# A change to a kernel

A Trainium2 kernel in raw Bass. Each change is traced through the code before it is run; then its result is given, and at the end why.

## The inputs

From the reference program:

~~~python
kernel_name = 'mk_gps_d2_gnn_r32_340c74'
~~~

The reference program's inputs, by name, type and shape:

~~~text
x: float32 [3125, 256]
src: int32 [50000]
dst: int32 [50000]
edge_attr_2: float32 [50000, 2]
edge_weight: float32 [50000]
L0_gnn_weight: float32 [256, 256]
L0_gnn_bias: float32 [256]
L0_mix_t: float32 [4]
L0_mix_w_qkv: float32 [256, 384]
L0_mix_mem_kv: float32 [2, 4, 32, 4]
L0_mix_w_out: float32 [128, 256]
L0_mix_b_out: float32 [256]
L0_mix_g_out: float32 [256]
L0_mix_g_pre: float32 [256]
L0_ffn_Wr: float32 [256, 8]
L0_ffn_W1s: float32 [256, 1024]
L0_ffn_b1s: float32 [1024]
L0_ffn_W2s: float32 [1024, 256]
L0_ffn_b2s: float32 [256]
L0_ffn_W1p: float32 [8, 256, 1024]
L0_ffn_b1p: float32 [8, 1024]
L0_ffn_W2p: float32 [8, 1024, 256]
L0_ffn_b2p: float32 [8, 256]
L1_gnn_W_forward: float32 [64, 256]
L1_gnn_W_reverse: float32 [64, 256]
L1_gnn_attn_forward: float32 [1, 4, 64]
L1_mix_Wqkv: float32 [1536, 256]
L1_mix_Wout: float32 [256, 512]
L1_mix_bout: float32 [256]
L1_ffn_W_gat: float32 [256, 16]
L1_ffn_att_src: float32 [4, 4]
L1_ffn_att_dst: float32 [4, 4]
L1_ffn_b_gat: float32 [16]
L1_ffn_ln_gamma: float32 [16]
L1_ffn_ln_beta: float32 [16]
L1_ffn_W1: float32 [4, 256, 512]
L1_ffn_b1: float32 [4, 512]
L1_ffn_W2: float32 [4, 512, 256]
L1_ffn_b2: float32 [4, 256]
L1_ffn_edge_index: int32 [2, 32768]
~~~

## The kernel

This version passes the check below. Parts that the changes do not touch are left out, as marked.

~~~python
import math
from contextlib import ExitStack
import concourse.bass as bass
from concourse import mybir
F32 = mybir.dt.float32
I32 = mybir.dt.int32
BF16 = mybir.dt.bfloat16
ALU = mybir.AluOpType
ACT = mybir.ActivationFunctionType
AX = mybir.AxisListType
ds = bass.ds
P = 128
D = 256
N = 3125
T = -(-N // P)
LAST = N - (T - 1) * P
NP = T * P
KD = D // P
GROUP = 256
# ... lines 20 to 23 left out
EDGES = 50000
# ... lines 25 to 30 left out
    def __init__(self, eng, sem):
        self.eng, self.sem, self.n = eng, sem, 0
    def then(self, ins, extra=0):
        ins.then_inc(self.sem, 1)
        self.n += 1
        self.eng.wait_ge(self.sem, self.n + extra)
class Core:
    def __init__(self, nc, inputs, out):
        self.nc, self.a, self.out = nc, inputs, out
        self.kept = []
        self.spent = []
    def sb(self, ctx, name, shape, dt=F32):
        return ctx.enter_context(self.nc.sbuf_tensor(name, shape, dt))
    def sem(self, ctx, name):
        if any(ctx is k for k in self.kept):
            return ctx.enter_context(self.nc.semaphore(name))
        self.spent.append(self.nc.alloc_semaphore(name=name))
        return self.spent[-1]
# ... lines 49 to 64 left out
    c.bank = ctx.enter_context(nc.psum_tensor("banks", [P, 8, 512], F32))
    c.met = c.sem(ctx, "met")
    c.row_norm = c.sb(ctx, "row_norm", [P, T])
    c.X = c.sb(ctx, "x", [P, T, D])
    c.XT = c.sb(ctx, "xT", [P, T * 260])
    c.xT = c.XT[:, 0:KD * NP].rearrange("p (k n) -> p k n", k=KD)
    c.ident = c.sb(ctx, "ident", [P, P])
    c.before = c.sb(ctx, "before", [P, P])
    c.ones = c.sb(ctx, "ones", [P, 512])
    c.iota = c.sb(ctx, "iota", [P, 512])
    c.part = c.sb(ctx, "part", [P, 1])
# ... lines 76 to 115 left out
class Edges:
    def __init__(self, c, name, count, key, val, payload, ctx, group=GROUP, width=4, rounds=False, head=0):
        self.name, self.key, self.val, self.payload = name, key, val, payload
        self.slot, self.count, self.width = None, count, width
        self.per = key.shape[1]
        self.spare = P * self.per - count
        self.group = group
        self.body_groups = RING * P // group
        self.tiles = slot_tiles(self.count, group)
        self.groups = self.tiles * P // group
        self.head = head
        self.slots = c.nc.dram_tensor(f"slots_{name}", [P * self.tiles + self.per, width], F32, kind="Internal").ap()
        self.group_tile = c.sb(ctx, f"group_tile_{name}", [1, self.groups], I32)
        self.last_round = c.sb(ctx, f"last_round_{name}", [P, T]) if rounds else None
        self.filled = c.sem(ctx, f"slots_filled_{name}")
        self.ranked = c.sem(ctx, f"ranked_{name}")
    def hold_records(self, c, ctx):
        self.rows = c.sb(ctx, f"slot_row_{self.name}", [P, self.per], I32)
        self.rec = c.sb(ctx, f"rec_{self.name}", [P, self.per, self.width])
class Ranking:
    def __init__(self, c, ctx, e, bank):
        J = e.per
        self.c, self.e, self.ps = c, e, bank
        self.key = c.sb(ctx, f"key_{e.name}", [P, J], I32)
        self.val = c.sb(ctx, f"val_{e.name}", [P, J], I32)
        self.hi_i = c.sb(ctx, f"hi_i_{e.name}", [P, J], I32)
        self.hi = c.sb(ctx, f"hi_{e.name}", [P, J])
        self.words = e.payload.shape[1] // J
        self.pay = c.sb(ctx, f"pay_{e.name}", [P, J * self.words])
        self.one_hot = c.sb(ctx, f"in_tile_{e.name}", [P, 2, J])
        self.seen = c.sb(ctx, f"seen_{e.name}", [P, 2, J])
        self.reached = c.sb(ctx, f"reached_{e.name}", [P, T])
        self.pos = c.sb(ctx, f"pos_{e.name}", [P, J])
        self.posf = c.sb(ctx, f"posf_{e.name}", [P, J])
        self.cnt = c.sb(ctx, f"cnt_{e.name}", [P, T])
        self.num_i = c.sb(ctx, f"num_i_{e.name}", [P, T], I32)
        self.num = c.sb(ctx, f"num_{e.name}", [P, T])
        self.upto = c.sb(ctx, f"upto_{e.name}", [P, T])
        self.first = c.sb(ctx, f"first_{e.name}", [P, T])
        self.own = c.sb(ctx, f"upto_own_{e.name}", [T, T])
        self.own_upto = c.sb(ctx, f"upto_column_{e.name}", [T, 1])
        self.past = c.sb(ctx, f"past_tile_{e.name}", [T, e.groups])
        self.fill = c.sb(ctx, f"fill_{e.name}", [P, e.tiles, e.width])
        self.key_in = c.sem(ctx, f"targets_loaded_{e.name}")
        self.loaded = c.sem(ctx, f"edges_loaded_{e.name}")
        self.step = c.sem(ctx, f"rank_step_{e.name}")
        self.counted = c.sem(ctx, f"counted_{e.name}")
        self.summed = c.sem(ctx, f"count_summed_{e.name}")
        self.empty = c.sem(ctx, f"empty_slots_{e.name}")
        self.past_ready = c.sem(ctx, f"past_ready_{e.name}")
        self.past_summed = c.sem(ctx, f"past_summed_{e.name}")
    def load(self, sp):
        e = self.e
        sp.dma_start(self.key[:], e.key).then_inc(self.key_in, 16)
        sp.dma_start(self.val[:], e.val).then_inc(self.loaded, 16)
        sp.dma_start(self.pay[:], e.payload).then_inc(self.loaded, 16)
        sp.wait_ge(self.empty, 1)
        sp.dma_start(e.slots[0:P * e.tiles, :].rearrange("(p t) w -> p (t w)", p=P),
                     self.fill[:].rearrange("p t w -> p (t w)")).then_inc(e.filled, 16)
        sp.wait_ge(e.filled, 16)
# ... lines 176 to 185 left out
        self.ch = Chain(dve, self.step)
        ch = self.ch
# ... lines 188 to 207 left out
        e, ch, words = self.e, self.ch, self.words
# ... lines 209 to 222 left out
    def find(self, dve, buckets, lo, hi, start, keep=False):
        c, ch, cols = self.c, self.ch, slice(lo, hi)
        dve.wait_ge(self.step, ch.n)
        at = ch.n
# ... lines 227 to 251 left out
        ch.n = at + 2 * w
    def rows(self, dve, lo, hi):
        c, e, ch, cols = self.c, self.e, self.ch, slice(lo, hi)
# ... lines 255 to 269 left out
        c, e, ch = self.c, self.e, self.ch
# ... lines 271 to 282 left out
    r, met = Ranking(c, ctx, e, c.bank[:, 0, :]), c.met
# ... lines 284 to 311 left out
    def __init__(self, c, name, key, val, ctx):
        self.name, self.key, self.val = name, key, val
        self.per = key.shape[1]
        self.count = P * self.per
        self.starts = c.nc.dram_tensor(f"starts_{name}", [self.count + NP, START_W], F32, kind="Internal").ap()
        self.states = c.nc.dram_tensor(f"states_{name}", [self.count + P, STATE_W], F32, kind="Internal").ap()
        self.idx = c.sb(ctx, f"source_{name}", [P, self.per], I32)
        self.start_at = c.sb(ctx, f"start_at_{name}", [P, T], I32)
        self.end_at = c.sb(ctx, f"end_at_{name}", [P, T], I32)
        self.from_row = c.sb(ctx, f"from_row_{name}", [P, T])
# ... lines 322 to 326 left out
def sort_stage(c, block, ctx, e, met_n):
    J = e.per
    batches = J // BATCH
    PER_STRIPE = STRIPE // BATCH
    LOOK = 512 // (2 * T)
# ... lines 332 to 352 left out
    upto = c.sb(ctx, "tile_upto", [P, T])
    node = c.sb(ctx, "node_work", [P, 5, T])
    node_i = c.sb(ctx, "node_work_i", [P, 2, T], I32)
    loaded, step, consts, gapped = (c.sem(ctx, f"sort_{k}") for k in ("loaded", "step", "consts", "gapped"))
# ... lines 357 to 361 left out
    met = c.met
# ... lines 363 to 465 left out
    def _(dve):
        ch = Chain(dve, step)
# ... lines 468 to 520 left out
        total = c.bank[:, 5, 0:T]
# ... lines 522 to 530 left out
        full, last, wide, one = (node[:, k, :] for k in range(4))
# ... lines 532 to 551 left out
        for g in range(looks):
            lo, hi = g * LOOK, min(J, (g + 1) * LOOK)
# ... lines 554 to 577 left out
class Placing:
    def __init__(self, c, ctx, e, bank):
        self.e, self.bank = e, bank
        self.iota16 = c.sb(ctx, "iota16", [P, e.per], BF16)
        self.apart = c.sb(ctx, "lanes_apart", [P, 2, BATCH, P], BF16)
        self.lane_hot = c.sb(ctx, "lane_one_hot", [P, 2, BATCH, VALUE_PARTS, P], BF16)
        self.col_hot = c.sb(ctx, "column_one_hot", [P, 2, BATCH, e.per], BF16)
# ... lines 585 to 601 left out
    def lanes(self, act, b):
# ... lines 603 to 610 left out
        for k in range(BATCH):
            j = b * BATCH + k
            for q in range(VALUE_PARTS):
                op = act.activation(self.lane_hot[:, b % 2, k, q, :], self.apart[:, b % 2, k, :], ACT.Relu,
                                    bias=e.value[:, q, j:j + 1], scale=e.minus[:, q, j:j + 1])
# ... lines 616 to 632 left out
def scatter_records(c, block, ctx, e, begin=0, end=None):
    end = e.per if end is None else end
    turns = c.sem(ctx, f"scatter_turns_{e.name}_{begin}")
    moved = [c.sem(ctx, f"records_moved_{e.name}_{begin}_{h}") for h in range(2)]
    @block.gpsimd
    def _(pool):
        pool.wait_ge(e.ranked, 1)
        pool.wait_ge(e.filled, 16)
        for j in range(begin, end):
            h, turn = (j - begin) % RING // HALF, (j - begin) // RING
            if e.head and j == e.head:
                pool.wait_ge(e.ranked, 2)
                pool.sem_inc(turns, 1)
            if turn and (j - begin) % HALF == 0:
                pool.wait_ge(moved[h], 16 * HALF * turn)
                pool.sem_inc(turns, 1)
            pool.indirect_dma_start(e.slots, bass.IndirectOffsetOnAxis(e.rows[:, j:j + 1], 0), e.rec[:, j, :], None)\
                .then_inc(moved[h], 16)
            breathe(c, pool)
        for h in range(2):
            pool.wait_ge(moved[h], 16 * sum((j - begin) % RING // HALF == h for j in range(begin, end)))
def norm_stage(c, block, ctx, name, met_n, first, rows=None):
    X = c.X
    stats = c.sb(ctx, f"stats_{name}", [P, T, 6])
    mv = c.sb(ctx, f"mean_var_{name}", [P, T, 2])
    var = c.sb(ctx, f"var_{name}", [P, T])
    rstd = c.sb(ctx, f"rstd_{name}", [P, T])
    scale = c.sb(ctx, f"scale_{name}", [P, T])
    gain = c.sb(ctx, f"gain_{name}", [P, T])
# ... lines 662 to 668 stand in the diff
    root_ready = c.sem(ctx, f"root_ready_{name}")
    normed = c.sem(ctx, f"normed_{name}")
    turned = c.sem(ctx, f"turned_{name}")
    copied = c.sem(ctx, f"turned_copied_{name}")
    kept = c.sem(ctx, f"residual_kept_{name}")
    met = c.met
    @block.vector
    def _(dve):
        ch = Chain(dve, step)
# ... lines 678 to 681 left out
        for t in range(T):
            dve.bn_aggr(mv[:, t, :], stats[:, t, :]).then_inc(step, 1)
# ... lines 684 to 689 left out
        if first:
# ... lines 691 to 697 left out
            ch.then(dve.reciprocal(scale[:], sd[:]))
            ch.then(dve.tensor_tensor(scale[:], scale[:], rstd[:], ALU.mult))
            ch.then(dve.tensor_scalar(gain[:], rstd[:], 1.0, None, ALU.add))
            ch.then(dve.tensor_tensor(shift[:], rstd[:], mv[:, :, 0], ALU.mult))
        else:
            ch.then(dve.tensor_copy(scale[:], rstd[:]))
        def residual(t):
            dve.wait_ge(normed, t + 1)
# ... lines 706 to 718 stand in the diff
        if first:
            residual(T - 1)
        meet(dve, met, met_n)
    @block.tensor
    def _(pe):
        for t in range(T):
            k = t % ring
            pe.wait_ge(normed, t + 1)
# ... lines 727 to 733 stand in the diff
    def _(act):
        act.wait_ge(var_ready, 1)
        act.activation(sd[:], var[:], ACT.Sqrt).then_inc(root_ready, 1)
# ... lines 737 to 739 left out
        for t in range(T):
            act.wait_ge(turned, t + 1)
            act.copy(c.xT[:, :, t * P:(t + 1) * P], ps[t % ring][:, :, :]).then_inc(copied, 1)
# ... lines 743 to 748 left out
def mix0_stage(c, block, ctx, met_n):
# ... lines 750 to 774 left out
    step = c.sem(ctx, "mix0_step")
# ... lines 776 to 781 left out
    top_ready, top_t, diag_ready, top_bc = (c.sem(ctx, f"k_top_{s}") for s in ("ready", "t", "diag", "bc"))
    k_shift, k_exp, q_shift, q_exp = (c.sem(ctx, s) for s in ("k_shifted", "k_exped", "q_shifted", "q_exped"))
    ctx_ready, ctx_out, mat_ready, mat_out = (c.sem(ctx, s) for s in ("ctx_ready", "ctx_out", "mat_ready", "mat_out"))
    q_ready, q_turned, q_copied, y_ready, y_out = \
        (c.sem(ctx, s) for s in ("q_ready", "q_turned", "q_copied", "y0_ready", "y0_out"))
    ss_ready, ss_root = c.sem(ctx, "ss_ready"), c.sem(ctx, "ss_root")
    met = c.met
    q, k, v = (qkv[:, :, i * HID0:(i + 1) * HID0] for i in range(3))
    @block.sync
    def _(sp):
# ... lines 792 to 795 left out
        for i, name in enumerate(("b_out0", "g_out0", "gnn0_b")):
            sp.dma_start(row[:, i, :], a[name].partition_broadcast(P)).then_inc(in_w, 16)
# ... lines 798 to 807 left out
    def _(pe):
# ... lines 809 to 823 left out
        pe.transpose(c.bank[:, 4, 0:P], k_top[:], c.ident[:]).then_inc(top_t, 1)
        pe.wait_ge(diag_ready, 1)
        pe.matmul(c.bank[:, 5, 0:HID0], c.ones[:, 0:P], k_diag[:], start=True, stop=True).then_inc(top_bc, 1)
# ... lines 827 to 865 left out
    def _(dve):
        ch = Chain(dve, step)
# ... lines 868 to 915 left out
        with dve.Fori(0, T) as t:
            flat = lambda b: b[:, ds(t, 1), :].rearrange("p a d -> p (a d)")
# ... lines 918 to 925 left out
        e.slot = c.sb(ctx, f"slot_{e.name}", [P, e.tiles, e.width])
# ... lines 927 to 938 left out
    at = HALF * h
# ... lines 940 to 957 left out
def sum0_stage(c, block, ctx, e, placing, ranking):
# ... lines 959 to 962 left out
    step = c.sem(ctx, "sources_unpacked")
# ... lines 964 to 1002 left out
    def _(dve):
        ch = Chain(dve, step)
# ... lines 1005 to 1050 left out
        ranking.rows(dve, 0, other.per)
        ranking.tiles(dve)
        placing.unpack(dve, ch)
CHUNK_TILES = 5
CHUNK = CHUNK_TILES * P
# ... lines 1056 to 1061 stand in the diff
    top, best = buf("top", [P, T]), buf("best", [P, T])
    wide = lambda b: b[:].rearrange("p (t o) -> p t o", o=1).to_broadcast(s)
    ch.then(dve.tensor_scalar(rank[:], c.iota[:, 0:n].rearrange("p (o e) -> p o e", o=1).to_broadcast(s),
                              -1.0, float(n), ALU.mult, ALU.add))
    ch.then(dve.tensor_copy(rest[:], logits))
    for turn in range(2):
        ch.then(dve.tensor_reduce(top[:], rest[:], AX.X, ALU.max))
# ... lines 1069 to 1075 stand in the diff
        ch.then(dve.tensor_tensor(pick[:], eq[:], wide(best), ALU.is_equal))
        if turn == 0:
            ch.then(dve.tensor_copy(sel[:], pick[:]))
            ch.then(dve.scalar_tensor_tensor(rest[:].rearrange("p t e -> p (t e)"), pick[:].rearrange("p t e -> p (t e)"),
                                             3.0e38, rest[:].rearrange("p t e -> p (t e)"), ALU.mult, ALU.subtract))
# ... lines 1081 to 1091 stand in the diff
GROUPS0 = up((PAIRS0 + EXPERTS0 * (GROUP - 1)) // GROUP, 2)
SLOTS0 = GROUPS0 * GROUP
def clear_slots0(c, block, ctx, er):
# ... lines 1095 to 1097 left out
    rows = c.slot_x[0:SLOTS0, :].rearrange("(p r) d -> p (r d)", p=P)
    width = SLOTS0 // P * D
    @block.scalar
    def _(act):
        act.wait_ge(zeroed, 1)
        for at in range(0, width, 2048):
            act.dma_start(rows[:, at:at + 2048], zero[:]).then_inc(c.slots_cleared, 16)
        act.dma_start(er.starts[0:er.count, :].rearrange("(p j) w -> p (j w)", p=P), zero[:, 0:er.per * START_W])\
           .then_inc(cleared, 16)
        act.dma_start(er.states[er.count:er.count + P, :], zero[:, 0:STATE_W]).then_inc(cleared, 16)
        act.wait_ge(c.slots_cleared, 16 * (width // 2048))
        act.wait_ge(cleared, 32)
# ... lines 1110 to 1118 stand in the diff
    upto = c.sb(ctx, "taken_upto", s3)
    num_i = c.sb(ctx, "expert_groups_i", [P, n], I32)
    num = c.sb(ctx, "expert_groups", [P, n])
    last = c.sb(ctx, "expert_last", [P, n])
    first = c.sb(ctx, "expert_first", [P, n])
# ... lines 1124 to 1203 stand in the diff
    @block.gpsimd
    def _(pool):
        pool.wait_ge(c.routed, 1)
        pool.wait_ge(c.slots_cleared, 16 * (SLOTS0 // P * D // 2048))
        for t in range(T):
            for k in range(CHOSEN):
                pool.indirect_dma_start(c.slot_x, bass.IndirectOffsetOnAxis(c.slot_to[:, t, k:k + 1], 0),
                                        c.XN[:, t, :], None).then_inc(sent, 16)
                breathe(c, pool)
        pool.wait_ge(sent, 16 * T * CHOSEN)
        pool.sem_inc(c.sent_all, 1)
def fetch_outputs0(c, block, ctx):
# ... lines 1216 to 1220 left out
    def _(pool):
        pool.wait_ge(c.outputs_stored, 1)
        for j in range(T * CHOSEN):
            if j >= RING:
                pool.wait_ge(c.ring_used, j - RING + 1)
                pool.sem_inc(c.ring_turns, 1)
            pool.indirect_dma_start(c.out_ring[:, j % RING, :], None, c.slot_y,
# ... lines 1228 to 1244 stand in the diff
    x_ready = c.sem(ctx, "slot_xT_ready")
    h_ready = c.sem(ctx, "hidden_ready_private")
    h_done = c.sem(ctx, "hidden_gelu_private")
    y_ready = c.sem(ctx, "out_ready_private")
    y_done = c.sem(ctx, "out_biased_private")
    pairs = GROUPS0 // 2
    @block.sync
    def _(sp):
# ... lines 1253 to 1278 stand in the diff
        with sp.Fori(0, pairs - 1) as i:
            step(i, 0, False)
            step(i, 1, False)
# ... lines 1282 to 1288 left out
    def _(pe):
# ... lines 1290 to 1297 left out
        def group(i, b, tail):
            pe.wait_ge(x_ready, i * 2 + b + 3)
            pe.wait_ge(weights_in[b], i * 64 + 64)
            for f in range(FC):
                pe.wait_ge(h_done, i * (2 * FC) + (b * FC + f + 1))
# ... lines 1303 to 1305 left out
                mm.then_inc(h_ready, 1)
            if not (tail and b == 1):
                turn(i + b, 1 - b)
            for j in range(SUB):
                pe.wait_ge(y_done, i * (2 * SUB) + (b * SUB + j + 1))
                for f in range(FC):
                    if j == 0:
                        pe.wait_ge(h_done, i * (2 * FC) + (b * FC + f + 1 + 4))
                    mm = pe.matmul(c.bank[:, 6 + j, 0:D], hid[:, f, j * P:(j + 1) * P], w2[:, b, f, :],
                                   start=f == 0, stop=f == FC - 1)
                mm.then_inc(y_ready, 1)
# ... lines 1317 to 1324 left out
    def _(act):
        act.sem_inc(h_done, 4)
        act.sem_inc(y_ready, 1)
        with act.Fori(0, pairs) as i:
            for b in range(2):
                act.wait_ge(weights_in[b], i * 64 + 64)
                act.wait_ge(y_ready, i * (2 * SUB) + (b * SUB + 1))
                for f in range(FC):
                    act.wait_ge(h_ready, i * (2 * FC) + (b * FC + f + 1))
                    act.activation(hid[:, f, :], c.bank[:, f % 4, 0:GROUP], ACT.Gelu, bias=b1[:, b, f:f + 1])\
                       .then_inc(h_done, 1)
        meet(act, met, met_n)
    @block.vector
    def _(dve):
        dve.sem_inc(x_ready, 2)
        dve.sem_inc(y_done, 2)
        dve.sem_inc(stored[0], 16)
        dve.sem_inc(stored[1], 16)
        def copy_xT(i, b):
            dve.wait_ge(turned, i * 2 + b + 1)
            dve.tensor_copy(xT[:, b, :, :].rearrange("p k n -> p (k n)"), c.bank[:, 4 + b, :]).then_inc(x_ready, 1)
        def group(i, b, tail):
# ... lines 1347 to 1349 left out
            for j in range(SUB):
                dve.wait_ge(y_ready, i * (2 * SUB) + (b * SUB + j + 1 + 1))
                dve.tensor_tensor(y[:, b, j, :], c.bank[:, 6 + j, 0:D], b2[:, b, :], ALU.add).then_inc(y_done, 1)
# ... lines 1353 to 1359 left out
def expert_weights(c, ctx, name, E, F):
    k = min(E, 2)
    w1 = c.sb(ctx, f"w1_{name}", [P, k, KD, F])
    w2 = c.sb(ctx, f"w2_{name}", [P, k, F // P, D])
    b1 = c.sb(ctx, f"b1_{name}", [P, E * F // P])
    b2 = c.sb(ctx, f"b2_{name}", [P, E, D])
    biases = c.sem(ctx, f"biases_loaded_{name}")
    loaded = [c.sem(ctx, f"expert_loaded_{name}_{i}") for i in range(k)]
    return w1, w2, b1, b2, biases, loaded
def load_shared0(c, block, weights):
    w1, w2, b1, b2, biases, loaded = weights
    @block.sync
    def _(sp):
        sp.dma_start(w1[:, 0, :, :], c.a["w1s"].rearrange("(k p) f -> p k f", p=P)).then_inc(loaded[0], 16)
        sp.dma_start(w2[:, 0, :, :], c.a["w2s"].rearrange("(f p) d -> p f d", p=P)).then_inc(loaded[0], 16)
        sp.dma_start(b1[:], c.a["b1_0"][:, EXPERTS0 * FF0 // P:]).then_inc(biases, 16)
        sp.dma_start(b2[:, 0, :], c.a["b2_0"][EXPERTS0 * D:].partition_broadcast(P)).then_inc(biases, 16)
def experts_stage(c, block, ctx, name, met_n, F, experts, b1_rows, b2_rows, gates, weights=None,
                  chunks=None, beside=None):
    E, FC = len(experts), F // P
    begin, end = (0, CHUNKS) if chunks is None else chunks
    nc_, nt = end - begin, (end - begin) * CHUNK_TILES
    w1, w2, b1, b2, biases, loaded = expert_weights(c, ctx, name, E, F) if weights is None else weights
    hid = c.sb(ctx, f"hidden_{name}_{begin}", [P, FC, 2, HALF_CHUNK])
    part = c.sb(ctx, f"expert_out_{name}_{begin}", [P, 2, D])
    h_ready = c.sem(ctx, f"hidden_ready_{name}_{begin}")
    h_done = c.sem(ctx, f"hidden_gelu_{name}_{begin}")
    y_ready = c.sem(ctx, f"out_ready_{name}_{begin}")
    y_done = c.sem(ctx, f"out_added_{name}_{begin}")
    biased = c.sem(ctx, f"out_biased_{name}_{begin}")
    met = c.met
# ... lines 1391 to 1440 left out
        def add(e, tile, x, gate, t):
            dve.wait_ge(y_ready, tile + (e * nt + 1))
            dve.wait_ge(y_done, tile + (e * nt + CHUNK_TILES))
            dve.tensor_tensor(part[:, 0, :], c.bank[:, 4 + t % 4, 0:D], b2[:, e, :], ALU.add)\
                .then_inc(biased, 1)
            dve.wait_ge(biased, tile + (e * nt + 1))
            dve.scalar_tensor_tensor(x, part[:, 0, :], gate, x, ALU.mult, ALU.add).then_inc(y_done, 1)
# ... lines 1448 to 1467 left out
        total = T * CHOSEN
# ... lines 1469 to 1484 left out
MSG = FEAT + HEADS1
# ... lines 1486 to 1498 left out
    rows = c.arena[:, 0:T * 2 * MSG].rearrange("p (t m) -> p t m", m=2 * MSG)
    loaded, folded, copied, ready, out, stored = (c.sem(ctx, f"table1_{k}") for k in
                                                  ("loaded", "folded", "copied", "ready", "evacuated", "stored"))
    met = c.met
# ... lines 1503 to 1549 left out
        at = place[0]
        place[0] += math.prod(shape)
        assert place[0] <= ARENA
        flat = c.arena[:, at:place[0]]
# ... lines 1554 to 1568 left out
    loaded, centred, kv_ready, squared, var_ready, rooted, normed, step = \
        (c.sem(ctx, f"mix1_{k}") for k in ("loaded", "centred", "kv_ready", "squared", "var", "rooted", "normed", "step"))
    kv_used, dots_ready, dots_out, mat_ready, mat_out, mat2_ready, mat2_out, y_ready, y_out = \
        (c.sem(ctx, f"mix1_{k}") for k in ("kv_used", "dots_ready", "dots_out", "mat_ready", "mat_out", "mat2_ready",
                                           "mat2_out", "y_ready", "y_out"))
    met = c.met
# ... lines 1575 to 1637 left out
        ch = Chain(dve, step)
        dve.wait_ge(loaded, 64)
        rows = wkv[:].rearrange("p k (g f) -> p (k g) f", f=FEAT)
# ... lines 1641 to 1705 left out
    top = c.sb(ctx, "score_top", [P, HEADS1])
# ... lines 1707 to 1715 left out
    step = c.sem(ctx, "sum1_step")
    turned_back = c.sem(ctx, "reverse_weighed")
    top_ready, top_t, diag_ready, spread, shifted, exped = \
        (c.sem(ctx, f"score_{k}") for k in ("top", "top_t", "diag", "spread", "shifted", "exped"))
# ... lines 1720 to 1724 left out
    met = c.met
# ... lines 1726 to 1797 left out
        ch = Chain(dve, step)
# ... lines 1799 to 1803 left out
        def wide(col, i, n):
            return e.slot[:, i * RING:(i + 1) * RING, col:col + 1].to_broadcast([P, RING, n])
# ... lines 1806 to 1845 left out
        def weigh(i, h):
            dve.wait_ge(exped, i + 1)
            at, shape = HALF * h, [P, BY_DVE[h], HEADS1, FEAT + 1]
            first = i % ring_rounds * RING + at
            m = c.raw[:, first:first + BY_DVE[h], 0:FEAT + 1].rearrange("p t (o f) -> p t o f", o=1).to_broadcast(shape)
            w = prob[:, i % 2, at:at + BY_DVE[h], :].rearrange("p t (h o) -> p t h o", o=1).to_broadcast(shape)
            dve.tensor_tensor(val[:, at:at + BY_DVE[h], :, :], m, w, ALU.mult).then_inc(val_dve, 1)
# ... lines 1853 to 1927 left out
ROW_G = HID_G + NE1
# ... lines 1929 to 1936 left out
    loaded, ready, step, stored, out, low_ready, low_back = \
        (c.sem(ctx, f"table_g_{k}") for k in ("loaded", "ready", "step", "stored", "out", "low", "low_back"))
    met = c.met
# ... lines 1940 to 1968 left out
        ch = Chain(dve, step)
# ... lines 1970 to 1991 left out
SUMS = NE1 * SUM_W
def attend_stage(c, block, ctx, er, y, b2, b2_in, met_n):
    a, J = c.a, er.per
    cuts = list(zip(SLOT_CUTS[:-1], SLOT_CUTS[1:]))
    wide = max(hi - lo for lo, hi in cuts)
# ... lines 1997 to 2002 left out
        lo = ends_at[0]
# ... lines 2004 to 2007 left out
    agg, part = (node_part(SUMS).rearrange("p (t w) -> p t w", w=SUMS) for _ in range(2))
# ... lines 2009 to 2019 left out
    rows = c.sb(ctx, "source_rows", [P, 2, wide, ROW_G])
    lifted = c.sb(ctx, "source_lifted", [P, NE1, wide])
    top = c.sb(ctx, "running_max", [P, 2, NE1, wide])
# ... lines 2023 to 2034 left out
    FC = FF1 // P
    w1 = c.sb(ctx, "w1_1", [P, 2, KD, FF1])
    w2 = c.sb(ctx, "w2_1", [P, 2, FC, D])
    b1 = c.sb(ctx, "b1_1", [P, EXPERTS1 * FC])
    hid = c.sb(ctx, "hidden_1", [P, FC, 2, HALF_CHUNK])
    b1_in = c.sem(ctx, "b1_loaded_1")
    expert_in = [c.sem(ctx, f"expert_loaded_1_{k}") for k in range(2)]
    h_ready, h_done, y_ready, y_done = (c.sem(ctx, f"expert1_{k}") for k in
                                        ("hidden_ready", "hidden_gelu", "out_ready", "out_kept"))
    step = c.sem(ctx, "attend_step")
# ... lines 2045 to 2048 left out
    args_ready, exped = c.sem(ctx, "edge_args_ready"), c.sem(ctx, "edge_args_exped")
# ... lines 2050 to 2059 left out
    met = c.met
# ... lines 2061 to 2082 left out
        for k, (lo, hi) in enumerate(cuts):
# ... lines 2084 to 2123 left out
        for k, (lo, hi) in enumerate(cuts):
# ... lines 2125 to 2215 left out
    def _(dve):
        ch = Chain(dve, step)
# ... lines 2218 to 2229 left out
        for b, (lo, hi) in enumerate(pieces):
# ... lines 2231 to 2304 left out
        for k, (lo, hi) in enumerate(cuts):
# ... lines 2306 to 2350 left out
        for b, (lo, hi) in enumerate(((0, FIRST), (FIRST, T))):
# ... lines 2352 to 2371 left out
        total, extra = heads(agg), heads(part)
# ... lines 2373 to 2384 left out
def finish_stage(c, block, ctx, y, met_n):
    gated = c.sem(ctx, "experts_gated")
    stored = c.sem(ctx, "stored")
    met = c.met
    groups = [range(lo, min(lo + CHUNK_TILES, T)) for lo in range(0, T, CHUNK_TILES)]
    @block.sync
    def _(sp):
        stores = 0
        for g, tiles in enumerate(groups):
            sp.wait_ge(gated, EXPERTS1 * CHUNK_TILES * (g + 1))
            lo, hi = tiles[0], min(tiles[-1] + 1, T - 1)
# ... lines 2396 to 2407 left out
    def _(dve):
        done = 0
        for tiles in groups:
            for x in range(EXPERTS1):
                for t in tiles:
                    row = y[:, x, t, :].rearrange("p (k d) -> p k d", k=KD) if x < EXPERTS1 - 1 else c.xT[:, :, t * P:(t + 1) * P]
                    into = c.X[:, t, :].rearrange("p (k d) -> p k d", k=KD)
                    if x:
                        dve.wait_ge(gated, done - CHUNK_TILES + 1)
# ... lines 2417 to 2419 left out
def gates1_stage(c, block, ctx, met_n):
# ... lines 2421 to 2424 left out
    step, var_ready, rooted, to_exp, exped = (c.sem(ctx, f"gates1_{k}") for k in
                                              ("step", "var", "rooted", "shifted", "exped"))
    met = c.met
    shape = [P, T, HID_G]
    @block.scalar
    def _(act):
        act.wait_ge(var_ready, 1)
        act.activation(v[:], v[:], ACT.Sqrt).then_inc(rooted, 1)
        act.wait_ge(to_exp, 1)
        act.activation(c.gates1[:], c.gates1[:], ACT.Exp).then_inc(exped, 1)
# ... lines 2435 to 2442 left out
    def _(dve):
        ch = Chain(dve, step)
        s = c.score16[:]
        wide = lambda b: b[:].rearrange("p (t o) -> p t o", o=1).to_broadcast(shape)
# ... lines 2447 to 2464 left out
def build(nc, a, out, upto=4):
    c = Core(nc, a, out)
    c.upto = upto
    with ExitStack() as top:
# ... lines 2469 to 2472 left out
        c.slot_x = nc.dram_tensor("slot_x", [SLOTS0 + CHOSEN * P, D], F32, kind="Internal").ap()
        c.slot_y = nc.dram_tensor("slot_y", [SLOTS0, D], F32, kind="Internal").ap()
        c.slots_cleared = c.sem(top, "slots_cleared")
        e1 = Edges(c, "gnn1", EDGES, a["dst"], a["src"], a["edge_attr_2"], top, rounds=True)
# ... lines 2477 to 2479 left out
        with ExitStack() as l0:
# ... lines 2481 to 2495 left out
            with ExitStack() as s, nc.Block() as block:
                clear_slots0(c, block, s, er)
                load_slots(c, block, s, e0)
                sum0_stage(c, block, s, e0, Placing(c, s, er, c.bank[:, 7, :]), Ranking(c, s, e1, c.bank[:, 6, :]))
            c.clear_spent()
        if c.upto >= 2:
            with ExitStack() as l1:
                c.kept.append(l1)
                m = 4
                with ExitStack() as s, nc.Block() as block:
                    c.group_expert = c.sb(s, "group_expert", [1, GROUPS0], I32)
                    c.XN = c.sb(s, "normed_rows", [P, T, D])
                    c.slot_from = c.sb(s, "slot_from", [P, T, CHOSEN], I32)
                    c.slot_to = c.sb(s, "slot_to", [P, T, CHOSEN], I32)
                    c.gate_of = c.sb(s, "gate_of", [P, T, CHOSEN])
# ... lines 2511 to 2528 stand in the diff
                            stage(st, m)
                c.clear_spent()
                if c.upto >= 3:
# ... lines 2532 to 2556 left out
                if c.upto >= 4:
# ... lines 2558 to 2562 left out
                    b2 = c.sb(l1, "b2_1", [P, EXPERTS1, D])
# ... lines 2564 to 2613 left out
~~~

## The check

Each version is built for the chip and then run in the instruction-level simulator with its race detector on. The run must end, and the outputs must be finite and agree with the reference within bounds. A version can fail by a data race, a semaphore race, a deadlock, NaN or inf, wrong values, a read of memory that it has not written, or a refusal by the build. The simulator fills memory that was never written with NaN and refuses most reads of bytes that still belong to an earlier tile.

## Change 1, to the kernel above

~~~diff
--- before.py
+++ after.py
@@ -662,7 +662,8 @@
     shift = c.sb(ctx, f"shift_{name}", [P, T])
     sd = c.sb(ctx, f"sd_{name}", [P, T])
     ring = 4
-    xn = c.sb(ctx, f"xn_{name}", [P, ring, D])
+    xn = c.sb(ctx, f"xn_{name}", [P, ring, D]) if rows is None else None
+    row_of = lambda t: xn[:, t % ring, :] if rows is None else rows[:, t, :]
     ps = [c.bank[:, k, 0:KD * P].rearrange("p (h n) -> p h n", h=KD) for k in range(ring)]
     step = c.sem(ctx, f"norm_step_{name}")
     var_ready = c.sem(ctx, f"var_ready_{name}")
@@ -706,13 +707,10 @@
             dve.tensor_scalar(X[:, t, :], X[:, t, :], gain[:, t:t + 1], shift[:, t:t + 1], ALU.mult, ALU.subtract)\
                 .then_inc(kept, 1)
         for t in range(T):
-            k = t % ring
-            if t >= ring:
+            if rows is None and t >= ring:
                 dve.wait_ge(turned, t - ring + 1)
-            dve.tensor_scalar(xn[:, k, :], X[:, t, :], mv[:, t, 0:1], scale[:, t:t + 1], ALU.subtract, ALU.mult)\
+            dve.tensor_scalar(row_of(t), X[:, t, :], mv[:, t, 0:1], scale[:, t:t + 1], ALU.subtract, ALU.mult)\
                 .then_inc(normed, 1)
-            if rows is not None:
-                dve.tensor_scalar(rows[:, t, :], X[:, t, :], mv[:, t, 0:1], scale[:, t:t + 1], ALU.subtract, ALU.mult)
             if first:
                 if t >= 1:
                     residual(t - 1)
@@ -727,7 +725,7 @@
             if t >= ring:
                 pe.wait_ge(copied, t - ring + 1)
             for h in range(KD):
-                mm = pe.transpose(ps[k][:, h, :], xn[:, k, h * P:(h + 1) * P], c.ident[:])
+                mm = pe.transpose(ps[k][:, h, :], row_of(t)[:, h * P:(h + 1) * P], c.ident[:])
             mm.then_inc(turned, 1)
         meet(pe, met, met_n)
     @block.scalar
@@ -1056,6 +1054,10 @@
 HALF_CHUNK = CHUNK // 2
 CHUNKS = T // CHUNK_TILES
 def top2_gates(c, dve, ch, ctx, name, logits, n, gates, to_exp, exped):
+    sel, pick, weigh = top2_picks(c, dve, ch, ctx, name, logits, n, gates, to_exp)
+    weigh(exped)
+    return sel, pick
+def top2_picks(c, dve, ch, ctx, name, logits, n, gates, to_exp):
     s = [P, T, n]
     buf = lambda k, shape: c.sb(ctx, f"{k}_{name}", shape)
     rank, rest, eq, pick, sel = (buf(k, s) for k in ("rank", "rest", "equal", "pick", "sel"))
@@ -1069,7 +1071,6 @@
         if turn == 0:
             ch.then(dve.tensor_tensor(gates, logits, wide(top), ALU.subtract))
             dve.sem_inc(to_exp, 1)
-            dve.wait_ge(exped, 1)
         ch.then(dve.tensor_tensor(eq[:], rest[:], wide(top), ALU.is_equal))
         ch.then(dve.tensor_tensor(eq[:], eq[:], rank[:], ALU.mult))
         ch.then(dve.tensor_reduce(best[:], eq[:], AX.X, ALU.max))
@@ -1081,11 +1082,13 @@
             ch.then(dve.tensor_scalar(rest[:], rest[:], -1.0, None, ALU.mult))
         else:
             ch.then(dve.tensor_tensor(sel[:], sel[:], pick[:], ALU.add))
-    ch.then(dve.tensor_tensor(gates, gates, sel[:], ALU.mult))
-    ch.then(dve.tensor_reduce(top[:], gates, AX.X, ALU.add))
-    ch.then(dve.reciprocal(top[:], top[:]))
-    ch.then(dve.tensor_tensor(gates, gates, wide(top), ALU.mult))
-    return sel, pick
+    def weigh(exped):
+        dve.wait_ge(exped, 1)
+        ch.then(dve.tensor_tensor(gates, gates, sel[:], ALU.mult))
+        ch.then(dve.tensor_reduce(top[:], gates, AX.X, ALU.add))
+        ch.then(dve.reciprocal(top[:], top[:]))
+        ch.then(dve.tensor_tensor(gates, gates, wide(top), ALU.mult))
+    return sel, pick, weigh
 EXPERTS0, FF0 = 8, 1024
 CHOSEN = 2
 PAIRS0 = CHOSEN * N
@@ -1110,9 +1113,11 @@
     @block.vector
     def _(dve):
         dve.memset(zero[:], 0.0).then_inc(zeroed, 1)
-def router0_stage(c, block, ctx, met_n):
-    n = EXPERTS0
+def router0_stage(c, block, ctx, shared, private, met_n):
+    n, FC = EXPERTS0, FF0 // P
+    nt = SHARED_FIRST * CHUNK_TILES
     s3 = [P, T, n]
+    w1, w2, b1, b2, biases, shared_in = shared
     wr = c.sb(ctx, "w_router", [P, KD, n])
     gates = c.sb(ctx, "gates0", s3)
     slot = c.sb(ctx, "slot_of", s3)
@@ -1124,80 +1129,141 @@
     real = c.sb(ctx, "real", [P, 2])
     at = c.sb(ctx, "slot_at", [P, T, CHOSEN])
     of = c.sb(ctx, "expert_of", [1, GROUPS0])
-    loaded, ready, to_exp, exped, step, picked, ranked = (
-        c.sem(ctx, f"router_{k}") for k in ("loaded", "logits", "shifted", "exped", "step", "picked", "counted"))
+    chosen, second = (c.sb(ctx, f"{k}_pick", s3) for k in ("either", "second"))
+    hid = c.sb(ctx, "hidden_shared", [P, FC, 2, HALF_CHUNK])
+    part = c.sb(ctx, "shared_out", [P, D])
+    loaded, ready, to_exp, exped, step, picked, ranked, sums_read, listed = (
+        c.sem(ctx, f"router_{k}") for k in ("loaded", "logits", "shifted", "exped", "step", "picked", "counted",
+                                            "sums_read", "listed"))
+    h_ready, h_done, y_ready, y_done, biased = (
+        c.sem(ctx, f"shared_{k}") for k in ("hidden_ready", "hidden_gelu", "out_ready", "out_added", "out_biased"))
     met = c.met
     mask = [None]
+    logits, total, earlier = (c.bank[:, b, lo:lo + T * n] for b, lo in ((6, 0), (6, T * n), (7, 0)))
+    by_tile = lambda x: x.rearrange("p (t e) -> p t e", e=n)
     @block.vector
     def _(dve):
         ch = Chain(dve, step)
+        flat = lambda x: x.rearrange("p t e -> p (t e)")
+        def add(tile):
+            dve.wait_ge(y_ready, tile + 1)
+            if tile:
+                dve.wait_ge(y_done, tile)
+            dve.tensor_tensor(part[:], c.bank[:, 4 + tile % 4, 0:D], b2[:, 0, :], ALU.add).then_inc(biased, 1)
+            dve.wait_ge(biased, tile + 1)
+            x = c.X[:, tile, :]
+            dve.tensor_tensor(x, part[:], x, ALU.add).then_inc(y_done, 1)
+        ch.then(dve.tensor_scalar(real[:, 0:1], c.part[:], float(LAST), None, ALU.is_lt))
         dve.wait_ge(ready, 1)
-        sel, pick = top2_gates(c, dve, ch, ctx, "0", c.bank[:, 0, 0:T * n].rearrange("p (t e) -> p t e", e=n), n,
-                               gates[:], to_exp, exped)
-        mask[0] = sel
-        ch.then(dve.tensor_scalar(real[:, 0:1], c.part[:], float(LAST), None, ALU.is_lt))
-        ch.then(dve.tensor_scalar(sel[:, T - 1, :], sel[:, T - 1, :], real[:, 0:1], None, ALU.mult))
+        sel, pick, weigh = top2_picks(c, dve, ch, ctx, "0", by_tile(logits), n, gates[:], to_exp)
+        mask[0] = chosen
+        ch.then(dve.tensor_copy(chosen[:], sel[:]))
+        ch.then(dve.tensor_scalar(chosen[:, T - 1, :], chosen[:, T - 1, :], real[:, 0:1], None, ALU.mult))
         dve.sem_inc(picked, 1)
+        ch.then(dve.tensor_scalar(pick[:, T - 1, :], pick[:, T - 1, :], real[:, 0:1], None, ALU.mult))
+        ch.then(dve.tensor_tensor(second[:], chosen[:], pick[:], ALU.subtract))
+        ch.then(dve.tensor_scalar(real[:, 0:1], real[:, 0:1], -1.0, 1.0, ALU.mult, ALU.add))
         dve.wait_ge(ranked, 1)
-        total = c.bank[:, 1, 0:T * n].rearrange("p (t e) -> p t e", e=n)
         for e in range(n):
-            ch.then(dve.tensor_tensor_scan(upto[:, :, e], c.ones[:, 0:T], total[:, :, e], 0.0, ALU.mult, ALU.add))
+            op = dve.tensor_tensor_scan(upto[:, :, e], c.ones[:, 0:T], by_tile(total)[:, :, e], 0.0, ALU.mult, ALU.add)
+        ch.then(op)
         ch.then(dve.tensor_scalar(num_i[:], upto[:, T - 1, :], float(GROUP - 1), None, ALU.add))
         ch.then(dve.tensor_scalar(num_i[:], num_i[:], GROUP.bit_length() - 1, None, ALU.logical_shift_right))
         ch.then(dve.tensor_copy(num[:], num_i[:]))
         ch.then(dve.tensor_tensor_scan(last[:], c.ones[:, 0:n], num[:], 0.0, ALU.mult, ALU.add))
         ch.then(dve.tensor_tensor(first[:], last[:], num[:], ALU.subtract))
         ch.then(dve.tensor_scalar(first[:], first[:], float(GROUP), None, ALU.mult))
-        ch.then(dve.tensor_tensor(slot[:], upto[:], total, ALU.subtract))
-        ch.then(dve.tensor_tensor(slot[:], slot[:], c.bank[:, 2, 0:T * n].rearrange("p (t e) -> p t e", e=n), ALU.add))
+        ch.then(dve.tensor_tensor(slot[:], upto[:], by_tile(total), ALU.subtract))
+        ch.then(dve.tensor_tensor(slot[:], slot[:], by_tile(earlier), ALU.add))
+        dve.sem_inc(sums_read, 1)
         ch.then(dve.tensor_tensor(slot[:], slot[:],
                                   first[:].rearrange("p (o e) -> p o e", o=1).to_broadcast(s3), ALU.add))
+        for k, mine in ((1, pick), (0, second)):
+            ch.then(dve.tensor_tensor(upto[:], slot[:], mine[:], ALU.mult))
+            ch.then(dve.tensor_reduce(at[:, :, k], upto[:], AX.X, ALU.add))
+        ch.then(dve.tensor_copy(c.slot_from[:], at[:]))
+        for k in range(CHOSEN):
+            ch.then(dve.tensor_scalar(real[:, 1:2], c.part[:], float(SLOTS0 + k * P), real[:, 0:1], ALU.add, ALU.mult))
+            ch.then(dve.tensor_scalar(at[:, T - 1, k:k + 1], at[:, T - 1, k:k + 1], real[:, 1:2], None, ALU.add))
+        ch.then(dve.tensor_copy(c.slot_to[:], at[:]))
+        dve.sem_inc(c.routed, 1)
+        dve.wait_ge(biases, 32)
+        for tile in range(CHUNK_TILES):
+            add(tile)
         ch.then(dve.memset(of[:], 0.0))
         for e in range(n):
             ch.then(dve.scalar_tensor_tensor(of[:], c.iota[0:1, 0:GROUPS0], last[0:1, e:e + 1], of[:],
                                              ALU.is_ge, ALU.add))
         ch.then(dve.tensor_scalar(c.group_expert[:], of[:], float(n - 1), None, ALU.min))
-        ch.then(dve.tensor_scalar(pick[:, T - 1, :], pick[:, T - 1, :], real[:, 0:1], None, ALU.mult))
-        for k in (1, 0):
-            if k == 0:
-                ch.then(dve.tensor_tensor(pick[:], sel[:], pick[:], ALU.subtract))
-            ch.then(dve.tensor_tensor(upto[:], slot[:], pick[:], ALU.mult))
-            ch.then(dve.tensor_reduce(at[:, :, k], upto[:], AX.X, ALU.add))
-            ch.then(dve.tensor_tensor(upto[:], gates[:], pick[:], ALU.mult))
+        dve.sem_inc(listed, 1)
+        weigh(exped)
+        for k, mine in ((1, pick), (0, second)):
+            ch.then(dve.tensor_tensor(upto[:], gates[:], mine[:], ALU.mult))
             ch.then(dve.tensor_reduce(c.gate_of[:, :, k], upto[:], AX.X, ALU.add))
-        ch.then(dve.tensor_copy(c.slot_from[:], at[:]))
-        ch.then(dve.tensor_scalar(real[:, 0:1], real[:, 0:1], -1.0, 1.0, ALU.mult, ALU.add))
-        for k in range(CHOSEN):
-            ch.then(dve.tensor_scalar(real[:, 1:2], c.part[:], float(SLOTS0 + k * P), real[:, 0:1], ALU.add, ALU.mult))
-            ch.then(dve.tensor_scalar(at[:, T - 1, k:k + 1], at[:, T - 1, k:k + 1], real[:, 1:2], None, ALU.add))
-        ch.then(dve.tensor_copy(c.slot_to[:], at[:]))
-        dve.sem_inc(c.routed, 1)
+        for tile in range(CHUNK_TILES, nt):
+            add(tile)
         meet(dve, met, met_n)
     @block.sync
     def _(sp):
         sp.dma_start(wr[:], c.a["router0_w"].rearrange("(k p) n -> p k n", p=P)).then_inc(loaded, 16)
+        sp.wait_ge(listed, 1)
+        private.load(sp, 0, 0)
         meet(sp, met, met_n)
     @block.tensor
     def _(pe):
         pe.wait_ge(loaded, 16)
         for t in range(T):
             for k in range(KD):
-                mm = pe.matmul(c.bank[:, 0, t * n:(t + 1) * n], c.xT[:, k, t * P:(t + 1) * P], wr[:, k, :],
+                mm = pe.matmul(logits[:, t * n:(t + 1) * n], c.xT[:, k, t * P:(t + 1) * P], wr[:, k, :],
                                start=k == 0, stop=k == KD - 1)
         mm.then_inc(ready, 1)
-        pe.wait_ge(picked, 1)
-        sel = mask[0][:].rearrange("p t e -> p (t e)")
-        pe.matmul(c.bank[:, 1, 0:T * n], c.ones[:, 0:P], sel, start=True, stop=True)
-        pe.matmul(c.bank[:, 2, 0:T * n], c.before[:], sel, start=True, stop=True).then_inc(ranked, 1)
+        pe.wait_ge(shared_in[0], 32)
+        for i in range(SHARED_FIRST):
+            for f in range(FC):
+                if i * FC + f >= 2:
+                    pe.wait_ge(h_done, i * FC + f - 1)
+                for half in range(2):
+                    lo = i * CHUNK + half * HALF_CHUNK
+                    for k in range(KD):
+                        mm = pe.matmul(c.bank[:, 2 * (f % 2) + half, 0:HALF_CHUNK], w1[:, 0, k, f * P:(f + 1) * P],
+                                       c.xT[:, k, lo:lo + HALF_CHUNK], start=k == 0, stop=k == KD - 1)
+                mm.then_inc(h_ready, 1)
+            if i == 0:
+                pe.wait_ge(picked, 1)
+                sel = mask[0][:].rearrange("p t e -> p (t e)")
+                pe.matmul(total, c.ones[:, 0:P], sel, start=True, stop=True)
+                pe.matmul(earlier, c.before[:], sel, start=True, stop=True).then_inc(ranked, 1)
+            for t in range(CHUNK_TILES):
+                tile = i * CHUNK_TILES + t
+                if tile == 2:
+                    pe.wait_ge(sums_read, 1)
+                if tile >= 4:
+                    pe.wait_ge(y_done, tile - 3)
+                for f in range(FC):
+                    if t == 0:
+                        pe.wait_ge(h_done, i * FC + f + 1)
+                    mm = pe.matmul(c.bank[:, 4 + tile % 4, 0:D],
+                                   hid[:, f, :, :].rearrange("p a n -> p (a n)")[:, t * P:(t + 1) * P],
+                                   w2[:, 0, f, :], start=f == 0, stop=f == FC - 1)
+                mm.then_inc(y_ready, 1)
         meet(pe, met, met_n)
     @block.scalar
     def _(act):
         act.wait_ge(to_exp, 1)
         act.activation(gates[:], gates[:], ACT.Exp).then_inc(exped, 1)
+        act.wait_ge(biases, 32)
+        for i in range(SHARED_FIRST):
+            if i:
+                act.wait_ge(y_ready, i * CHUNK_TILES)
+            for f in range(FC):
+                act.wait_ge(h_ready, i * FC + f + 1)
+                act.activation(hid[:, f, :, :], c.bank[:, 2 * (f % 2):2 * (f % 2) + 2, 0:HALF_CHUNK], ACT.Gelu,
+                               bias=b1[:, f:f + 1]).then_inc(h_done, 1)
         meet(act, met, met_n)
 HEAD = 64
 PLACED_A_ROUND = 5
 SHARED_FIRST = 3
+SCATTERED_FIRST = 48
 BREATHS = 512
 def send_nodes0(c, block, ctx):
     sent = c.sem(ctx, "nodes_sent")
@@ -1228,17 +1294,31 @@
                                     bass.IndirectOffsetOnAxis(c.slot_from[:, j // CHOSEN, j % CHOSEN:j % CHOSEN + 1], 0))\
                 .then_inc(c.ring_in[j % RING], 16)
             breathe(c, pool)
-def private_experts_stage(c, block, ctx, met_n):
-    a, met, FC, SUB = c.a, c.met, FF0 // P, GROUP // P
-    w1 = c.sb(ctx, "w1_private", [P, 2, KD, FF0])
-    w2 = c.sb(ctx, "w2_private", [P, 2, FC, D])
-    b1 = c.sb(ctx, "b1_private", [P, 2, FC])
-    b2 = c.sb(ctx, "b2_private", [P, 2, D])
+class PrivateWeights:
+    def __init__(self, c, ctx):
+        FC = FF0 // P
+        self.a, self.group_expert = c.a, c.group_expert
+        self.w1 = c.sb(ctx, "w1_private", [P, 2, KD, FF0])
+        self.w2 = c.sb(ctx, "w2_private", [P, 2, FC, D])
+        self.b1 = c.sb(ctx, "b1_private", [P, 2, FC])
+        self.b2 = c.sb(ctx, "b2_private", [P, 2, D])
+        self.loaded = [c.sem(ctx, f"weights_in_{k}") for k in range(2)]
+    def load(self, sp, g, b):
+        a, FC = self.a, FF0 // P
+        e = sp.value_load(self.group_expert[0:1, ds(g, 1)], min_val=0, max_val=EXPERTS0 - 1)
+        sp.dma_start(self.w1[:, b, :, :], a["w1p"][ds(e, 1), :, :].rearrange("e (k p) f -> p (e k) f", p=P))\
+            .then_inc(self.loaded[b], 16)
+        sp.dma_start(self.b1[:, b, :], a["b1_0"][:, ds(e * FC, FC)]).then_inc(self.loaded[b], 16)
+        sp.dma_start(self.b2[:, b, :], a["b2_0"][ds(e * D, D)].partition_broadcast(P)).then_inc(self.loaded[b], 16)
+        sp.dma_start(self.w2[:, b, :, :], a["w2p"][ds(e, 1), :, :].rearrange("e (f p) d -> p (e f) d", p=P))\
+            .then_inc(self.loaded[b], 16)
+def private_experts_stage(c, block, ctx, weights, met_n):
+    met, FC, SUB = c.met, FF0 // P, GROUP // P
+    w1, w2, b1, b2, weights_in = weights.w1, weights.w2, weights.b1, weights.b2, weights.loaded
     rows = c.sb(ctx, "slot_rows", [P, 2, SUB, D])
     xT = c.sb(ctx, "slot_xT", [P, 2, KD, GROUP])
     hid = c.sb(ctx, "hidden_private", [P, FC, GROUP])
     y = c.sb(ctx, "slot_out", [P, 2, SUB, D])
-    weights_in = [c.sem(ctx, f"weights_in_{k}") for k in range(2)]
     rows_in = [c.sem(ctx, f"slot_rows_in_{k}") for k in range(2)]
     stored = [c.sem(ctx, f"slot_out_stored_{k}") for k in range(2)]
     turned = c.sem(ctx, "slot_rows_turned")
@@ -1253,26 +1333,17 @@
         def load_rows(g, b):
             sp.dma_start(rows[:, b, :, :], c.slot_x[ds(g * GROUP, GROUP), :].rearrange("(j p) d -> p j d", p=P))\
                 .then_inc(rows_in[b], 16)
-        def load_weights(g, b):
-            e = sp.value_load(c.group_expert[0:1, ds(g, 1)], min_val=0, max_val=EXPERTS0 - 1)
-            sp.dma_start(w1[:, b, :, :], a["w1p"][ds(e, 1), :, :].rearrange("e (k p) f -> p (e k) f", p=P))\
-                .then_inc(weights_in[b], 16)
-            sp.dma_start(b1[:, b, :], a["b1_0"][:, ds(e * FC, FC)]).then_inc(weights_in[b], 16)
-            sp.dma_start(b2[:, b, :], a["b2_0"][ds(e * D, D)].partition_broadcast(P)).then_inc(weights_in[b], 16)
-            sp.dma_start(w2[:, b, :, :], a["w2p"][ds(e, 1), :, :].rearrange("e (f p) d -> p (e f) d", p=P))\
-                .then_inc(weights_in[b], 16)
         def step(i, b, tail):
             g = i * 2 + b
             if not (tail and b == 1):
                 sp.wait_ge(y_done, i * (2 * SUB) + (b * SUB + 2))
-                load_weights(g + 1, 1 - b)
+                weights.load(sp, g + 1, 1 - b)
             if not tail:
                 sp.wait_ge(turned, g + 1)
                 load_rows(g + 2, b)
             sp.wait_ge(y_done, i * (2 * SUB) + (b + 1) * SUB + 2)
             sp.dma_start(c.slot_y[ds(g * GROUP, GROUP), :].rearrange("(j p) d -> p j d", p=P), y[:, b, :, :])\
                 .then_inc(stored[b], 16)
-        load_weights(0, 0)
         sp.wait_ge(c.sent_all, 1)
         load_rows(0, 0)
         load_rows(1, 1)
@@ -2511,18 +2582,19 @@
                     c.routed = c.sem(s, "routed")
                     c.sent_all = c.sem(s, "all_nodes_sent")
                     c.outputs_stored = c.sem(s, "slot_out_all_stored")
+                    scatter_records(c, block, s, e1, 0, SCATTERED_FIRST)
                     send_nodes0(c, block, s)
-                    scatter_records(c, block, s, e1)
+                    scatter_records(c, block, s, e1, SCATTERED_FIRST)
                     fetch_outputs0(c, block, s)
                     w_shared = expert_weights(c, s, "0", 1, FF0)
                     load_shared0(c, block, w_shared)
+                    w_private = PrivateWeights(c, s)
                     def shared(st, m, chunks, beside):
                         experts_stage(c, block, st, "0", m, FF0, [None], None, None, None,
                                       w_shared, chunks, beside)
                     for stage in (lambda st, m: norm_stage(c, block, st, "1", m, False, c.XN),
-                                  lambda st, m: router0_stage(c, block, st, m),
-                                  lambda st, m: shared(st, m, (0, SHARED_FIRST), None),
-                                  lambda st, m: private_experts_stage(c, block, st, m),
+                                  lambda st, m: router0_stage(c, block, st, w_shared, w_private, m),
+                                  lambda st, m: private_experts_stage(c, block, st, w_private, m),
                                   lambda st, m: shared(st, m, (SHARED_FIRST, CHUNKS), add_fetched0(c))):
                         m += 1
                         with ExitStack() as st:
~~~

### Trace

1. The hunks in order.
 - `norm_stage`: `xn` exists only when `rows is None`. `row_of(t)` names the one destination, the second write into `rows` goes, and the `turned` wait becomes conditional. PE transposes `row_of(t)`.
 - `top2_gates`: split into `top2_picks` and `weigh`, with the `exped` wait moved into `weigh`.
 - `router0_stage`: logits and sums move to banks 6 and 7. New are `chosen`, `second`, `hid`, `part`, `sums_read`, `listed` and five `shared_*` semaphores. Shared chunks 0 to 2 now run inside it, and SP loads the first private weights.
 - `PrivateWeights`: w1, w2, b1, b2 and `weights_in` are allocated in `s`, outside the stage.
 - `build`: the e1 scatter is split at 48 around `send_nodes0`, and one stage is dropped.

2. Norm. Does dropping `dve.wait_ge(turned, t - ring + 1)` let DVE overwrite a row PE is still reading? With `rows` given, tile t goes to `rows[:, t, :]`, 25 distinct rows, each written once, so there is no reuse. PE waits `normed, t + 1` before reading row t. `k` is still set on PE by `k = t % ring`, and on DVE nothing printed needs it after the change. `first` is False in this call. With `rows is None` the ring of four and its wait remain. Pool reads `c.XN` only after `c.routed`, which DVE raises a stage later.

3. `top2_picks`. ACT runs Exp in place on `gates` after `to_exp`. Does DVE touch `gates` before `exped`? The second turn uses `rest, top, eq, rank, best, pick, sel`; `gates` is written under `turn == 0` and next used in `weigh`, behind `dve.wait_ge(exped, 1)`. `top` is rewritten on turn 1 and again in `weigh`, on the same chain. `top2_gates` calls `weigh` at once, so its other callers get the same arithmetic.

4. Masking. Formerly `sel` was masked after the gates were normalised. Now `weigh` runs later, so would a masked `sel` give 1/0 in padding lanes? The mask goes on `chosen`, a copy; `sel` stays whole, so no zero sum arises. `pick` is masked and `second = chosen - pick`, which matches the old k = 1 and k = 0 choices. `real[:, 0:1]` is inverted only after both masks. `slot_from` is copied from `at` before the spare rows are added, as before.

5. Logits and sums in PSUM. T*n is 200, so logits take bank 6 columns 0:200, `total` 200:400, and `earlier` bank 7 0:200. `total` has `start=True` in the logits bank; the Trainium skill's PSUM page says such a matmul clears bits over the bank and not data. The logits groups are complete by then, and DVE's reads of logits end before `picked`, for which PE waits. That also excludes a bank collision between PE's write and DVE's read.

6. Output banks. Tile t uses bank 4 + t % 4. Tiles 0 and 1 use banks 4 and 5, free here. Tile 2 would hit bank 6: `if tile == 2: pe.wait_ge(sums_read, 1)`, raised after the instruction that adds `by_tile(earlier)`, the last read of either sum. Tile 3, bank 7, comes later on PE. Tile 4 waits `y_done` 1, tile 14 waits `y_done` 11, which covers tile 10, also in bank 6. DVE's bank read precedes `y_done` through `biased`.

7. Hidden banks. Unit g = i*8 + f uses banks 2*(f%2) and the next, and needs gelu g-2: `h_done >= g - 1`. At g = 2 that is 1; at i = 1, f = 0 it is 7, covering f = 6; at g = 23 it is 22. ACT overwrites `hid` for i = 1 after `y_ready` 5 and for i = 2 after 10. PE's first tile of a chunk waits `h_done` i*8 + f + 1. Each half is 320 columns, inside one bank.

8. Is there a circular wait? ACT waits `to_exp`, which DVE raises on the first turn after `ready`; PE raises `ready` before any shared work. PE then runs eight hidden units with ACT, waits `picked` (DVE needs nothing from `exped` for it), and raises `ranked`. DVE computes slots and raises `sums_read` before its first `y_ready` wait. PE's tile 4 needs `y_done` 1, supplied by `add(0)`. DVE adds tiles 0 to 4, raises `listed`, waits `exped` long since raised, then adds 5 to 14. PE can stall at tile 8 on `y_done` 5, already due from the first batch. All waits unwind; SP's `listed` wait sits before its `meet` and DVE raises it without SP.

9. `part` is a single buffer: `add(tile)` waits `y_done, tile` before overwriting it. `biased` and `y_done` have one producer, DVE. `y_ready` and `h_ready` come from PE alone, `h_done` from ACT alone. Weight waits are 32 = two DMAs on `loaded[0]`, and 32 = two on `biases`, matching `load_shared0`. `c.X` is read by no one else here; Pool sends `XN`.

10. Scans. Eight `tensor_tensor_scan`s now carry a single increment on the last. Could an earlier column still be in flight when `upto` is read? The outputs are disjoint columns and none reads another's output. The skill's PSUM page states VectorE queues are strict FIFO, and the VectorE page says the next op does not start until the pipe empties, so the last completion covers the earlier seven. The printed `lanes` loop assigns `op` similarly, though its increment line is left out. Some detector doubt remains.

11. Private weights. `private.load(sp, 0, 0)` reads `group_expert` after `listed`, raised behind the waited `tensor_scalar` that writes it. Its four DMAs give 64 on `weights_in[0]`, the count in `wait_ge(weights_in[b], i*64 + 64)` at i = 0, and the old `load_weights(0, 0)` is removed, so nothing counts twice. No earlier reader of these buffers exists.

12. Scatter. j runs 0..47, then 48..390, with semaphores named by `begin`. e1's `head` is 0, so the `ranked` 2 branch is off. Each call ends by waiting both `moved` totals. Pool then waits `routed`, which no Pool work gates in the printed lines.

13. Space. The private weights are 16384 + 16384 + 64 + 2048 = 34880 bytes, now live in every stage. Router temporaries are about 20480 (`hid`) + 1024 + 1600 + about 7 KiB of small ones, near 30 KiB, against 20480 bytes in the private stage. The peak grows by roughly 10 KiB there. The last shared stage also carries the 34880. `RING` and other allocations are left out, so no total can be formed.

14. Stage count. Four stages advance `m` instead of five; each of SP, PE, ACT and DVE calls `meet` in the router. The later use of `m` is left out.

15. Weighing. The riskiest new access is PE writing bank 6 at tile 2 over the routing sums; `pe.wait_ge(sums_read, 1)` closes it. Remaining doubts are SBUF room and the shared increment of the scans, neither shown to fail. The forecast is a pass.

Verdict before the run: it passes the check (chance of passing: 74 in 100).

### Result

The version passed the check. It also gave the right result on a Trainium2 chip.

## Why change 1 passed

A near version produced NaN or inf:

~~~text
NonfiniteError: top_0 has 600 nonfinite elements, 2.34375%
~~~

From that version to this one:

~~~diff
--- before.py
+++ after.py
@@ -1130,5 +1130,5 @@
     at = c.sb(ctx, "slot_at", [P, T, CHOSEN])
     of = c.sb(ctx, "expert_of", [1, GROUPS0])
-    second = c.sb(ctx, "second_pick", s3)
+    chosen, second = (c.sb(ctx, f"{k}_pick", s3) for k in ("either", "second"))
     hid = c.sb(ctx, "hidden_shared", [P, FC, 2, HALF_CHUNK])
     part = c.sb(ctx, "shared_out", [P, D])
@@ -1157,9 +1157,10 @@
         dve.wait_ge(ready, 1)
         sel, pick, weigh = top2_picks(c, dve, ch, ctx, "0", by_tile(logits), n, gates[:], to_exp)
-        mask[0] = sel
-        ch.then(dve.tensor_scalar(sel[:, T - 1, :], sel[:, T - 1, :], real[:, 0:1], None, ALU.mult))
+        mask[0] = chosen
+        ch.then(dve.tensor_copy(chosen[:], sel[:]))
+        ch.then(dve.tensor_scalar(chosen[:, T - 1, :], chosen[:, T - 1, :], real[:, 0:1], None, ALU.mult))
         dve.sem_inc(picked, 1)
         ch.then(dve.tensor_scalar(pick[:, T - 1, :], pick[:, T - 1, :], real[:, 0:1], None, ALU.mult))
-        ch.then(dve.tensor_tensor(second[:], sel[:], pick[:], ALU.subtract))
+        ch.then(dve.tensor_tensor(second[:], chosen[:], pick[:], ALU.subtract))
         ch.then(dve.tensor_scalar(real[:, 0:1], real[:, 0:1], -1.0, 1.0, ALU.mult, ALU.add))
         dve.wait_ge(ranked, 1)
~~~

The easiest break is the mask on the padded rows. `weigh` moved below the mask of tile `T - 1`, and it sums `gates * sel`, takes `reciprocal(top)` and multiplies by `wide(top)`. The code sets the rule: a row whose `sel` is all zero sums to 0, and its reciprocal is not finite.

In the near version `mask[0] = sel` and the mask is written into `sel` itself, before `weigh`. `LAST` is 3125 - 24*128 = 53, so 75 lanes of the last tile get a zero sum. The message fits: 75 lanes times 8 experts is 600, and 600 of 128*25*8 = 25600 is 2.34375%. `top_0` is the buffer `top`; the count of 600 suggests it was seen through the broadcast `wide(top)` of the last multiply, which is likely, as the message names no instruction.

This version keeps `sel` whole: `ch.then(dve.tensor_copy(chosen[:], sel[:]))` makes the copy, the mask goes on `chosen`, and `second` and the rank matmuls use `chosen`. Every row of `sel` keeps its picks, so the sum stays positive. The kernel before the change masked `sel` too, but only after the gates had been normalised.

The trace in hindsight. The forecast was right. Step 4 decided it: it asked whether a masked `sel` would "give 1/0 in padding lanes" and closed that with the copy into `chosen`, the fault the near version shows. Step 15 nonetheless ranked the bank 6 write as the riskiest access.

Step 10's inference is weaker than stated: the VectorE page also warns that the DRAIN is not a data-visibility fence and that an instruction that is not held starts earlier. The passing run settles the shared scan increment for the checker; the right result on the chip is an observation there, not a guarantee.

Step 12's upper index 390 rests on `per`, whose value is left out. Step 13 could form no space total and step 14 left later uses of `m` open; the result settles that the build fits and the run ends.

To carry over. When a normalisation is moved below an in-place mask on a buffer it sums, check whether any row can then sum to zero before `reciprocal`, padded rows included, and whether the mask works on a copy.
